# A change to a kernel

A Trainium2 kernel in Tile for eight cores. Each change is traced through the code before it is run; then its result is given, and at the end why.

## The inputs

From the reference program:

~~~python
kernel_name = 'mk_flamingo_gated_d1_seqx_r2_c312c7'
~~~

The reference program's inputs, by name, type and shape, before any split over the cores:

~~~text
x: bfloat16 [16, 224, 512]
ctx_1024: bfloat16 [16, 750, 512]
g_xattn: bfloat16 [1]
g_ffn: bfloat16 [1]
L0_xattn_Wq: bfloat16 [512, 512]
L0_xattn_Wk: bfloat16 [512, 512]
L0_xattn_Wv: bfloat16 [512, 512]
L0_xattn_Wo: bfloat16 [512, 512]
L0_ffn_w1: bfloat16 [8, 512, 2048]
L0_ffn_b1: bfloat16 [8, 2048]
L0_ffn_w2: bfloat16 [8, 2048, 512]
L0_ffn_b2: bfloat16 [8, 512]
~~~

## The kernel

This version passes the check below.

~~~python
import contextlib
import concourse.bass as bass
import concourse.tile as tile
from concourse import mybir
from concourse.masks import make_identity
from concourse.replica_groups import get_cc_xor_peer_info
BF = mybir.dt.bfloat16
F32 = mybir.dt.float32
AF = mybir.ActivationFunctionType
OP = mybir.AluOpType
ET = mybir.EngineType
D, H, DH, FF = 512, 16, 32, 2048
NB, T, S = 2, 224, 750
NT = 2
M = (128, 96)
KC, NKC = 125, 6
CYC = 0.5128
def input_shard_spec():
    e = ("core_a", "core_b", "hbm")
    return {
        "x": (e, None, None),
        "ctx_1024": (e, None, None),
        "L0_ffn_w1": (e, None, None),
        "L0_ffn_b1": (e, None),
        "L0_ffn_w2": (e, None, None),
        "L0_ffn_b2": (e, None),
    }
F0DMA = True
LOADS = "c0 wk0 x00 wk1 x01 c1 wq wv c3 cl x10 x11 wo b1 ga g b"
BEFORE = {"F": "D", "G": "F"}
ORDER = """
warm ident k000:637 ld_a00 st_a00 k010 ke000 rs_a00 k030 ke010 ld_a01 st_a01 k020 ke030 xn_a00 rs_a01 k011 ke020
xn_a01 tp_a00 ke011 k021 te_a00 tp_a01 ke021 k031 te_a01 k001 ke031 q00 ke001 q02 qe00 s000:348 qe02 q01 sig0000 v01
qe01 sig0001 s001 ve01 v05 sig0010 sig0011 k100 ve05 s002 cl ld_a10 st_a10 v12 sig0020 ld_a11 ke100 rs_a10 sig0021
s010 st_a11 v14 sig0101 ve12 rs_a11 sig0100 s011 ve14 v13 sig0110 xn_a10 xn_a11 te_a10 sig0111 k121 b1e ve13 te_a11
ld0 tg s012 ke121 q03 b2t sig0121 v04 qe03 sig0120 s020 ve04 k111 sig0201 ld1 q12 sig0200 ke111 s021 qe12 v03 sig0211
sig0210 s022 ve03 k101 sig0220 ld2 q10 sig0221 ke101 s030 qe10 v00 sig0300 sig0301 s031 ve00 v02 sig0310 ld3 sig0311
k110 ve02 s032 ke110 pv01 sig0320 pv02 sig0321 pve01 s100 pve02 pv00 sig1001 pv03 sig1000 pve00 s101 pve03 q11 sig1011
o01 qe11 sig1010 o00 oe01 st_f01 s102 v11 sig1020 oe00 rs_f01 sig1021 s110 ve11 k130 sig1100 st_f00 k120 sig1101 ke130
rs_f00 s111 ke120 v15 sig1111 xn_f01 xn_f00 x1b01 te_f01 sig1110 s112 ve15 te_f00 k131 sig1120 x1b00 shift0 q13
sig1121 ke131 s120 qe13 v10 enter sig1200 sig1201 s121 ve10 f00 sig1210 f05 sig1211 fe00 s122 fe05 f04 sig1221 sig1220
f02 fe04 s130 fe02 pv12 sig1301 pv10 sig1300 pve12 s131 pve10 f03 sig1311 sig1310 f01 fe03 s132 fe01 f07 sig1320
sig1321 pv11 fe07 ge2 pve11 pv13 ge0 f06 pve13 o10 fe06 ge1 o11 oe10 ge3 st_f10 yB0 yB1 oe11 rs_f10 yB2 yB3 st_f11 yA0
yeB rs_f11 xn_f10 yA1 sendB xn_f11 x1b10 tp_f11 yA2 te_f11 x1b11 tp_f10 yA3 te_f10 shift1 f14 yeA sendA f12 fe14 f13
fe12 f15 fe13 f16 fe15 f11 fe16 f17 fe11 f10 fe17 yC0 fe10 yC1 yC2 yC3 yD0 yeC yD1 yD2 sendC yD3 yF0 yeD sendD yF1 yE0
yE1 yF2 yF3 yE2 yeF yE3 sendF yG0 yeE yG1 sendE yG2 yG3 yeG sendG
"""
class Plan:
    def __init__(self):
        self.emit = {}
    def add(self, name, eng, dur, emit, **scheduling):
        self.emit[name] = emit
def kernel(tc: tile.TileContext, ins: dict, outs: list) -> None:
    nc = tc.nc
    out = outs[0]
    x_in, ctx_in = ins["x"], ins["ctx_1024"]
    wq, wk, wv, wo = (ins["L0_xattn_W" + c] for c in "qkvo")
    w1_in, b1_in, w2_in, b2_in = (ins["L0_ffn_" + c] for c in ("w1", "b1", "w2", "b2"))
    ctx_rows = ctx_in.rearrange("b s d -> (b s) d")
    st = contextlib.ExitStack()
    with st:
        sb = st.enter_context(tc.sbuf_pool(name="sb", bufs=1))
        rot = st.enter_context(tc.sbuf_pool(name="rot", bufs=2))
        pp = st.enter_context(tc.sbuf_pool(name="pp", bufs=4))
        gen = st.enter_context(tc.psum_pool(name="gen", bufs=2))
        scp = st.enter_context(tc.psum_pool(name="scp", bufs=3))
        ident = sb.tile([128, 128], BF, name="ident")
        warm = sb.tile([128, 512], BF, name="warm")
        wkT = sb.tile([128, 4, 512], BF, name="wkT")
        wqT = sb.tile([128, 4, 512], BF, name="wqT")
        wvT = sb.tile([128, 4, 512], BF, name="wvT")
        woT = sb.tile([128, 4, 512], BF, name="woT")
        ctxT = sb.tile([128, 4, 1504], BF, name="ctxT")
        ctxL = sb.tile([128, 4, 16], BF, name="ctxL")
        xs = [sb.tile([128, NT, D], BF, name=f"xs{b}") for b in range(NB)]
        w1 = sb.tile([128, 4, FF], BF, name="w1")
        w2 = sb.tile([128, 16, D], BF, name="w2")
        b1r = sb.tile([128, 16], BF, name="b1r")
        b1c = sb.tile([128, 16], F32, name="b1c")
        b2b = sb.tile([128, D], BF, name="b2b")
        b2t = sb.tile([128, D], F32, name="b2t")
        gb = sb.tile([128, 2], BF, name="gb")
        tg = sb.tile([128, 2], F32, name="tg")
        mhalf = sb.tile([128, 2], F32, name="mhalf")
        scr = sb.tile([128, 2], F32, name="scr")
        kT = sb.tile([128, 4, 1500], BF, name="kT")
        V = sb.tile([128, 12, D], BF, name="V")
        qT = [sb.tile([128, 4, T], BF, name=f"qT{b}") for b in range(NB)]
        xnT = [sb.tile([128, 4, T], BF, name=f"xnT{b}") for b in range(NB)]
        x2T = xnT
        oT = [sb.tile([128, 4, T], BF, name=f"oT{b}") for b in range(NB)]
        x1 = [[sb.tile([128, D], F32, name=f"x1_{b}{t}") for t in range(NT)] for b in range(NB)]
        x1g = [sb.tile([128, 384], F32, name=f"x1g{b}") for b in range(NB)]
        pre = sb.tile([128, 16, T], F32, name="pre", tag="preh")
        hT = [sb.tile([128, 16, T], BF, name="hT0"), None]
        groups = {"f": 1, "h": 2, "q": 4}
        pieces = [("A", 0, "f", 0, 512), ("B", 0, "h", 0, 256), ("C", 0, "q", 0, 128),
                  ("D", 1, "q", 0, 128), ("E", 1, "f", 0, 256), ("F", 1, "f", 256, 512), ("G", 1, "h", 0, 256)]
        first_tok = {"f": 0, "h": 128, "q": 192}
        evs = {p[0]: sb.tile([128, 8, p[4] - p[3]], BF, name="ev" + p[0]) for p in pieces}
        mm = nc.tensor.matmul
        P = Plan()
        live = {}
        tr = nc.sync.dma_start_transpose
        def xload(b, t):
            nc.sync.dma_start(out=xs[b][:M[t], t, :], in_=x_in[b, 128 * t:128 * t + M[t], :])
        def ctx(lo, hi):
            return lambda: tr(out=ctxT[:, :, lo:hi], in_=ctx_rows[lo:hi, :])
        def weight(to, src, lo=0, hi=D):
            return lambda: tr(out=to[:, :, lo:hi], in_=src[lo:hi, :])
        loads = dict(
            c0=(512, ctx(0, 512)), c1=(240, ctx(512, 752)), c3=(736, ctx(752, 1488)),
            wk0=(256, weight(wkT, wk, 0, 256)), wk1=(256, weight(wkT, wk, 256, 512)),
            wq=(512, weight(wqT, wq)), wv=(512, weight(wvT, wv)), wo=(512, weight(woT, wo)),
            cl=(16, lambda: tr(out=ctxL[:], in_=ctx_rows[1484:1500, :])),
            x00=(-128, lambda: xload(0, 0)), x01=(-96, lambda: xload(0, 1)), x10=(-128, lambda: xload(1, 0)), x11=(-96, lambda: xload(1, 1)),
            ga=(-20, lambda: nc.sync.dma_start(out=gb[:, 0:1], in_=ins["g_xattn"][:].unsqueeze(0).to_broadcast([128, 1]))),
            g=(-20, lambda: nc.sync.dma_start(out=gb[:, 1:2], in_=ins["g_ffn"][:].unsqueeze(0).to_broadcast([128, 1]))),
            b1=(16, lambda: tr(out=b1r[:], in_=b1_in[:, :].rearrange("a (c p) -> (a c) p", p=128))),
            b=(-128, lambda: nc.sync.dma_start(out=b2b[:], in_=b2_in[:, :].to_broadcast([128, D]))))
        arrive, end, was = {}, 1000, None
        for name in LOADS.split():
            rows, start = loads[name]
            start()
            end += {(1, 1): 280, (0, 1): 190, (1, 0): 105, (0, 0): 190}.get((was, rows > 0), 245)
            end += 3.5 * rows if rows > 0 else -2.85 * rows
            was = int(rows > 0)
            end += 700 if name == "cl" else 0
            arrive[name] = end + 950
        w1v = w1_in[0].rearrange("(c p) f -> p c f", p=128)
        w2v = w2_in[0].rearrange("(c p) d -> p c d", p=128)
        nc.vector.memset(warm[:], 0.0)
        nc.vector.memset(mhalf[:], -0.5)
        nc.scalar.activation(scr[:], mhalf[:], AF.Sigmoid)
        make_identity(nc, ident[:])
        def filler(w):
            cols = live.pop("fill", 0)
            while cols > 32:
                n = min(cols, 512)
                mm(w[:, 0:n], lhsT=warm[:, 0:128], rhs=warm[:, 0:n], start=True, stop=True)
                cols -= n
        def psum(key, shape, dt=F32):
            t = gen.tile(shape, dt, name="g_" + key, tag="gen")
            live[key] = t
            if dt is F32 and len(shape) == 2 and shape[1] == 512:
                filler(t)
            live.pop("fill", 0)
            return t
        def warmup():
            w = psum("warm", [128, 512])
            for _ in range(9):
                mm(w[:], lhsT=warm[:, 0:128], rhs=warm[:], start=True, stop=True)
        P.add("warm", "PE", 4200, warmup, prio=0, take={"gen": 1}, give={"gen": 1}, at=600)
        small = {}
        def ln(tag, src, b, t, deps, prio):
            m = M[t]
            def stats():
                s6 = rot.tile([m, 6], F32, name="s6_" + tag, tag="s6")
                mv = sb.tile([m, 2], F32, name="mv_" + tag)
                ve = sb.tile([m, 1], F32, name="ve_" + tag)
                small[tag] = dict(mv=mv, ve=ve)
                nc.vector.bn_stats(out=s6[:], in_=src())
                nc.vector.bn_aggr(out=mv[:], in_=s6[:])
                nc.vector.tensor_scalar(out=ve[:], in0=mv[:, 1:2], scalar1=1e-5, scalar2=None, op0=OP.add)
            P.add("st_" + tag, "DVE", 1000, stats, deps=deps, prio=prio)
            def rstd():
                r = sb.tile([m, 1], F32, name="rs_" + tag)
                small[tag]["rs"] = r
                nc.gpsimd.tensor_tensor(out=r[:], in0=small[tag]["ve"][:], in1=mhalf[:m, 0:1], op=OP.pow)
            P.add("rs_" + tag, "POOL", 505, rstd, deps=["st_" + tag], prio=prio)
            def norm():
                xn = rot.tile([m, D], BF, name="xn_" + tag, tag="xn")
                small[tag]["xn"] = xn
                nc.vector.tensor_scalar(out=xn[:], in0=src(), scalar1=small[tag]["mv"][:, 0:1],
                                        scalar2=small[tag]["rs"][:], op0=OP.subtract, op1=OP.mult)
            P.add("xn_" + tag, "DVE", 456, norm, deps=["rs_" + tag], prio=prio)
        def transposes(tag, dst, t, prio, by_dma):
            m, cols = M[t], slice(128 * t, 128 * t + M[t])
            if by_dma:
                P.add("te_" + tag, "SP", 100, lambda: nc.sync.dma_start_transpose(out=dst[:, :, cols], in_=small[tag]["xn"][:]),
                      deps=["xn_" + tag], prio=prio, lat=2900)
                return
            def pe():
                p = psum("T" + tag, [128, 4, m], BF)
                for k in range(4):
                    nc.tensor.transpose(p[:, k, :], small[tag]["xn"][:, k * 128:(k + 1) * 128], ident[:m, :m])
            P.add("tp_" + tag, "PE", 260, pe, deps=["xn_" + tag, "ident"], prio=prio, take={"gen": 1}, lat=200)
            def ev():
                nc.vector.tensor_copy(out=dst[:, :, cols], in_=live["T" + tag][:])
            P.add("te_" + tag, "DVE", 310, ev, deps=["tp_" + tag], prio=prio, give={"gen": 1})
        P.add("ident", "POOL", 10, lambda: None, prio=0, at=700)
        for n, (wt, wv_, lo) in enumerate(((w1, w1v, 0), (w1, w1v, 1), (w2, w2v, 0), (w2, w2v, 1))):
            def wload(n=n, wt=wt, wv_=wv_, lo=lo):
                cut = (slice(None), slice(None), slice(lo * 1024, lo * 1024 + 1024)) if n < 2 else (slice(None), slice(lo * 8, lo * 8 + 8))
                nc.sync.dma_start(out=wt[cut], in_=wv_[cut])
            P.add(f"ld{n}", "SP", 3180, wload, deps=[], after=["te_a11"] if n == 0 else [f"ld{n - 1}"], lat=2000)
        def gate():
            nc.scalar.activation(tg[:], gb[:], AF.Tanh)
        P.add("tg", "ACT", 300, gate, prio=3, at=arrive["g"])
        P.add("b1e", "DVE", 120, lambda: nc.vector.tensor_copy(out=b1c[:], in_=b1r[:]), prio=1, at=arrive["b1"])
        P.add("b2t", "POOL", 1534, lambda: nc.gpsimd.tensor_scalar(out=b2t[:], in0=b2b[:], scalar1=tg[:, 1:2], scalar2=None, op0=OP.mult),
              deps=["tg"], prio=3, at=arrive["b"])
        P.add("cl", "DVE", 120, lambda: nc.vector.tensor_copy(out=ctxT[:, :, 1488:1500], in_=ctxL[:, :, 4:16]), prio=2, at=arrive["cl"])
        for b in range(NB):
            for t in range(NT):
                tag = f"a{b}{t}"
                src = (lambda b=b, t=t: xs[b][:M[t], t, :])
                dep_at = arrive[f"x{b}{t}"]
                P.add(f"ld_{tag}", "POOL", 1, lambda: None, prio=0, at=dep_at, lat=0)
                ln(tag, src, b, t, [f"ld_{tag}"], 1 if b == 0 else 3)
                transposes(tag, xnT[b], t, 1 if b == 0 else 3.2, b == 1)
            for g in range(4):
                def qpe(b=b, g=g):
                    p = psum(f"q{b}{g}", [128, 512])
                    for k in range(4):
                        mm(p[:, 0:T], lhsT=wqT[:, k, g * 128:(g + 1) * 128], rhs=xnT[b][:, k, :], start=k == 0, stop=k == 3)
                def qev(b=b, g=g):
                    nc.vector.tensor_copy(out=qT[b][:, g, :], in_=live[f"q{b}{g}"][:, 0:T])
                P.add(f"q{b}{g}", "PE", 4 * T * CYC, qpe, deps=[f"te_a{b}{t}" for t in range(NT)],
                      prio=(1.5 if b == 0 else 4.0) + g * 0.2, at=arrive["wq"], take={"gen": 1}, lat=200)
                P.add(f"qe{b}{g}", "DVE", 298, qev, deps=[f"q{b}{g}"], prio=1.5, give={"gen": 1})
                for hf in range(2):
                    lo, hi = ((0, 512), (512, 750)) if b == 0 else ((750, 1125), (1125, 1500))
                    lo, hi = (lo, hi)[hf] if isinstance(lo, tuple) else (lo, hi)
                    early = b == 0
                    def kpe(b=b, g=g, hf=hf, lo=lo, hi=hi, early=early):
                        if early:
                            p = scp.tile([128, 2, 512], F32, name=f"k{b}{g}{hf}", tag="sc")[:, 0, :]
                            filler(p)
                            p = p[:, 0:hi - lo]
                            live[f"k{b}{g}{hf}"] = p
                        else:
                            p = psum(f"k{b}{g}{hf}", [128, hi - lo])
                        for k in range(4):
                            mm(p, lhsT=wkT[:, k, g * 128:(g + 1) * 128], rhs=ctxT[:, k, lo:hi], start=k == 0, stop=k == 3)
                    def kev(b=b, g=g, hf=hf, lo=lo, hi=hi, early=early):
                        src = live[f"k{b}{g}{hf}"]
                        if early:
                            nc.scalar.copy(out=kT[:, g, lo:hi], in_=src)
                        else:
                            nc.vector.tensor_copy(out=kT[:, g, lo:hi], in_=src[:])
                    at = max(arrive["wk0" if g < 2 else "wk1"], arrive[("c0", "c1")[hf] if b == 0 else ("c3", "cl")[hf]])
                    slots = {"sc": 2} if early else {"gen": 1}
                    P.add(f"k{b}{g}{hf}", "PE", 4 * (hi - lo) * (CYC if b or hf else 0.43), kpe, deps=["cl"] if b and hf else [],
                          prio=(1.6 if b == 0 else 4.0) + g * 0.2, at=at, take=slots, lat=200)
                    P.add(f"ke{b}{g}{hf}", "ACT" if early else "DVE", 370 if early else 455, kev, deps=[f"k{b}{g}{hf}"], prio=1.6 if b == 0 else 3, give=slots)
            for c in range(NKC):
                lo = b * S + c * KC
                def vpe(b=b, c=c, lo=lo):
                    p = psum(f"v{b}{c}", [128, D])
                    for k in range(4):
                        mm(p[:KC, :], lhsT=ctxT[:, k, lo:lo + KC], rhs=wvT[:, k, :], start=k == 0, stop=k == 3)
                def vev(b=b, c=c):
                    nc.vector.tensor_copy(out=V[:KC, b * NKC + c, :], in_=live[f"v{b}{c}"][:KC, :])
                P.add(f"v{b}{c}", "PE", 4 * D * CYC, vpe, deps=["cl"] if b else [], prio=2.9 if b == 0 else 4.9,
                      at=max(arrive["wv"], arrive["c1" if b == 0 else "c3"]), take={"gen": 1}, lat=200)
                P.add(f"ve{b}{c}", "DVE", 598, vev, deps=[f"v{b}{c}"], prio=3, give={"gen": 1})
        for b in range(NB):
            for g in range(4):
                for dc in range(3):
                    first = dc == 0
                    def spe(b=b, g=g, dc=dc, first=first):
                        if first:
                            live[f"pt{b}{g}"] = pp.tile([128, 4, NKC, T], BF, name=f"pt{b}{g}", tag="pt")
                        tl = [scp.tile([128, 2, 512], F32, name=f"s{b}{g}{dc}{i}", tag="sc") for i in range(2)]
                        live[f"s{b}{g}{dc}"] = tl
                        for j in range(2):
                            lo = b * S + (dc * 2 + j) * KC
                            for q in range(4):
                                mm(tl[q // 2][:KC, q % 2, j * T:(j + 1) * T],
                                   lhsT=kT[32 * q:32 * q + 32, g, lo:lo + KC], rhs=qT[b][32 * q:32 * q + 32, g, :],
                                   start=True, stop=True, tile_position=(32 * q, 0))
                    deps = [f"qe{b}{g}", f"ke{b}{g}0"] + ([f"ke{b}{g}1"] if dc else [])
                    if b == 0 and dc == 0:
                        deps = [f"qe{b}{g}", f"ke{b}{g}0"]
                    P.add(f"s{b}{g}{dc}", "PE", 230, spe, deps=deps, prio=0.0, lat=200,
                          take={"sc": 4, **({"pt": 1} if first else {})}, mode="row",
                          after=[live["prev_s"]] if "prev_s" in live else [])
                    live["prev_s"] = f"s{b}{g}{dc}"
                    for i in range(2):
                        def sig(b=b, g=g, dc=dc, i=i):
                            nc.scalar.activation(live[f"pt{b}{g}"][:KC, 2 * i:2 * i + 2, 2 * dc:2 * dc + 2, :].rearrange("p h c q -> p h (c q)"),
                                                 live[f"s{b}{g}{dc}"][i][:KC, :, 0:2 * T], AF.Sigmoid, scale=DH ** -0.5)
                        P.add(f"sig{b}{g}{dc}{i}", "ACT", 798, sig, deps=[f"s{b}{g}{dc}"], prio=5 + b, give={"sc": 2})
                def pv(b=b, g=g):
                    p = psum(f"pv{b}{g}", [128, T])
                    for c in range(NKC):
                        for q in range(4):
                            hd = (4 * g + q) * DH
                            mm(p[32 * q:32 * q + 32, :], lhsT=V[:KC, b * NKC + c, hd:hd + DH],
                               rhs=live[f"pt{b}{g}"][:KC, q, c, :], start=c == 0, stop=c == NKC - 1, tile_position=(0, 32 * q))
                def pve(b=b, g=g):
                    nc.vector.tensor_copy(out=oT[b][:, g, :], in_=live[f"pv{b}{g}"][:])
                nxt = 4 * b + g + 1
                P.add(f"pv{b}{g}", "PE", 690, pv, deps=[f"sig{b}{g}{dc}{i}" for dc in range(3) for i in range(2)] + [f"ve{b}{c}" for c in range(NKC)],
                      prio=-1, after=[f"s{nxt // 4}{nxt % 4}1"] if nxt < 8 else [], take={"gen": 1}, give={"pt": 1}, mode="col", lat=200)
                P.add(f"pve{b}{g}", "DVE", 298, pve, deps=[f"pv{b}{g}"], prio=1, give={"gen": 1})
            for t in range(NT):
                m = M[t]
                def ope(b=b, t=t, m=m):
                    p = psum(f"o{b}{t}", [128, D])
                    for g in range(4):
                        mm(p[:m, :], lhsT=oT[b][:, g, 128 * t:128 * t + m], rhs=woT[:, g, :], start=g == 0, stop=g == 3)
                def oev(b=b, t=t, m=m):
                    nc.vector.scalar_tensor_tensor(out=x1[b][t][:m, :], in0=live[f"o{b}{t}"][:m, :], scalar=tg[:m, 0:1],
                                                   in1=xs[b][:m, t, :], op0=OP.mult, op1=OP.add)
                P.add(f"o{b}{t}", "PE", 4 * D * CYC, ope, deps=[f"pve{b}{g}" for g in range(4)] + ["tg"], prio=1.0,
                      at=arrive["wo"], take={"gen": 1}, lat=200)
                P.add(f"oe{b}{t}", "DVE", 663, oev, deps=[f"o{b}{t}"], prio=0.5, give={"gen": 1})
                tag = f"f{b}{t}"
                ln(tag, (lambda b=b, t=t, m=m: x1[b][t][:m, :]), b, t, [f"oe{b}{t}"], 0.6)
                transposes(tag, x2T[b], t, 0.8, F0DMA and b == 0)
                P.add(f"x1b{b}{t}", "POOL", 1217, lambda b=b, t=t, m=m: nc.gpsimd.tensor_tensor(
                    out=x1[b][t][:m, :], in0=x1[b][t][:m, :], in1=b2t[:m, :], op=OP.add), deps=[f"xn_{tag}", "b2t"], prio=5)
            def shift(b=b):
                for h in range(2):
                    nc.sync.dma_start(out=x1g[b][64 * h:64 * h + 64, 0:256], in_=x1[b][1][0:64, 256 * h:256 * h + 256])
                for q in range(4):
                    nc.sync.dma_start(out=x1g[b][32 * q:32 * q + 32, 256:384], in_=x1[b][1][64:96, 128 * q:128 * q + 128])
            P.add(f"shift{b}", "SP", 600, shift, deps=[f"x1b{b}1"], prio=1, lat=3000)
            for fp in range(8):
                def f1(b=b, fp=fp):
                    p = psum(f"f{b}{fp}", [128, 2, T])
                    for j in range(2):
                        f = 2 * fp + j
                        for k in range(4):
                            mm(p[:, j, :], lhsT=w1[:, k, f * 128:(f + 1) * 128], rhs=x2T[b][:, k, :], start=k == 0, stop=k == 3)
                P.add(f"f{b}{fp}", "PE", 8 * T * CYC, f1, deps=[f"te_f{b}{t}" for t in range(NT)] + ["ld0" if fp < 4 else "ld1"], prio=5.0 + b + 0.01 * fp, take={"gen": 1}, lat=200)
                if b == 0:
                    def fe(b=b, fp=fp):
                        for j in range(2):
                            f = 2 * fp + j
                            nc.vector.tensor_scalar(out=pre[:, f, :], in0=live[f"f{b}{fp}"][:, j, :], scalar1=b1c[:, f:f + 1], scalar2=None, op0=OP.add)
                    P.add(f"fe{b}{fp}", "DVE", 716, fe, deps=[f"f{b}{fp}", "b1e"], prio=4, give={"gen": 1})
                else:
                    def fe(b=b, fp=fp):
                        if hT[b] is None:
                            hT[b] = sb.tile([128, 16, T], BF, name="hT1", tag="preh")
                        for j in range(2):
                            f = 2 * fp + j
                            nc.scalar.activation(hT[b][:, f, :], live[f"f{b}{fp}"][:, j, :], AF.Gelu_apprx_tanh, bias=b1c[:, f:f + 1])
                    P.add(f"fe{b}{fp}", "ACT", 662, fe, deps=[f"f{b}{fp}", "b1e"], after=["ge3"], prio=7, give={"gen": 1})
            if b == 0:
                for i in range(4):
                    def ge(i=i):
                        nc.scalar.activation(hT[0][:, 4 * i:4 * i + 4, :], pre[:, 4 * i:4 * i + 4, :], AF.Gelu_apprx_tanh)
                    P.add(f"ge{i}", "ACT", 840 + (1300 if i == 0 else 0), ge, deps=[f"fe0{fp}" for fp in (2 * i, 2 * i + 1)], after=["sig1321"], prio=0)
        for c, (key, b, grp, lo, hi) in enumerate(pieces):
            w, split = hi - lo, groups[grp]
            n, tok = 128 // split, first_tok[grp]
            for kq in range(4):
                def f2(kq=kq, key=key, b=b, lo=lo, hi=hi, w=w, split=split, n=n, tok=tok):
                    if kq == 0:
                        psum("y" + key, [128, w])
                    p = live["y" + key]
                    for f in range(4 * kq, 4 * kq + 4):
                        for q in range(split):
                            at = dict(tile_position=(0, n * q)) if split > 1 else {}
                            mm(p[n * q:n * q + n, :], lhsT=hT[b][:, f, tok:tok + n], rhs=w2[:, f, D // split * q + lo:D // split * q + hi],
                               start=f == 0, stop=f == 15, **at)
                deps = ["ld2" if kq < 2 else "ld3"]
                deps += [f"ge{i}" for i in range(kq + 1)] if b == 0 else [f"fe1{fp}" for fp in range(2 * kq + 2)]
                after = [f"y{key}{kq - 1}"] if kq else [f"y{BEFORE[key]}3"] if key in BEFORE else []
                P.add(f"y{key}{kq}", "PE", 4 * w * CYC, f2, deps=deps, after=after, prio=7.0 + c - 0.01 * kq,
                      take={"gen": 1} if kq == 0 else None, lat=200 if kq == 3 else 0, mode=None if split == 1 else split)
            def yev(key=key, b=b, grp=grp, lo=lo, hi=hi):
                to = evs[key][:, 0, :]
                res = {"f": x1[b][0], "h": x1g[b], "q": x1g[b][:, 256:384]}[grp][:, lo:hi]
                nc.vector.scalar_tensor_tensor(out=to, in0=live["y" + key][:], scalar=tg[:, 1:2], in1=res, op0=OP.mult, op1=OP.add)
            P.add(f"ye{key}", "DVE", 130 + 1.04 * w, yev, deps=[f"y{key}3", f"x1b{b}0" if grp == "f" else f"shift{b}"], prio=0.3, give={"gen": 1})
        allout = out.rearrange("(r b) t d -> b t r d", b=NB)
        sem_of = {p[0]: n for n, p in enumerate(pieces)}
        def collect():
            if "cc" not in live:
                live["cc"] = st.enter_context(tc.collective(replica_groups=[list(range(8))],
                                                            shared_outs=[e[:] for e in evs.values()], sems=len(pieces)))
            return live["cc"]
        def store(key, b, grp, lo, hi):
            split = groups[grp]
            n, tok = 128 // split, first_tok[grp]
            last = key == pieces[-1][0]
            for q in range(split):
                col = D // split * q
                for i in range(2 if last else 1):
                    m = n // 2 if last else n
                    (nc.scalar if last and i else nc.sync).dma_start(
                        out=allout[b, tok + m * i:tok + m * i + m, :, col + lo:col + hi], in_=evs[key][n * q + m * i:n * q + m * i + m, :, :])
        P.add("enter", "POOL", 200, collect, at=40000, after=["te_a11", "te_f00", "te_f01"] if F0DMA else ["te_a11"], prio=0)
        for n, piece in enumerate(pieces):
            key = piece[0]
            def send(n=n, key=key, piece=piece):
                cc = collect()
                sem = cc.sems[sem_of[key]]
                ev = evs[key]
                for arm in tc.SwitchCoreId([ET.Pool, ET.SP] + [ET.Activation] * (key == pieces[-1][0]), n=512):
                    r = arm.logical % 8
                    if r:
                        to = get_cc_xor_peer_info(arm.logical, r, node_id_4=arm.node_id_4)
                        cc.remote_dma(ev[:, r, :], ev[:, 0, :], remote_sem=sem, pid=to.peer_pid,
                                      routing_id=to.peer_routing_id, dma_engine_mask=to.peer_dma_mask)
                    else:
                        inc = 0
                        if n == 0:
                            cc.wait_entry_barrier(synchronizes=[ev[:]])
                        for q in range(1, 8):
                            back = get_cc_xor_peer_info(arm.logical + q, q, node_id_4=arm.node_id_4)
                            inc += bin(back.peer_dma_mask).count("1")
                        cc.wait_inc(sem, inc, acquire=[ev[:]])
                        store(*piece)
            P.add(f"send{key}", "POOL", 300, send, deps=[f"ye{key}", "enter"], prio=1, lat=1520 + 5.08 * (piece[4] - piece[3]))
            P.add(f"store{key}", "DMA", 4 * (piece[4] - piece[3]) * (2 if piece[4] - piece[3] < 256 else 1) * 364 // 256, lambda: None, deps=[f"send{key}"])
        with tc.manual_schedule(engines={ET.PE, ET.Activation, ET.DVE, ET.Pool, ET.SP}):
            for item in ORDER.split():
                name, _, cols = item.partition(":")
                if cols:
                    live["fill"] = int(cols)
                P.emit[name]()
~~~

## The check

Each version is built for the chip and then run in the instruction-level simulator with its race detector on. The run must end, and the outputs must be finite and agree with the reference within bounds. A version can fail by a data race, a semaphore race, a deadlock, NaN or inf, wrong values, a read of memory that it has not written, or a refusal by the build. The simulator fills memory that was never written with NaN and refuses most reads of bytes that still belong to an earlier tile. Tile gives a tile its slot at its first write; tiles of one tag take their slots in the order in which the code first writes them, while other ready work may be reordered; a deadlock over slots is found when the kernel is built.

## Change 1, to the kernel above

~~~diff
--- before.py
+++ after.py
@@ -28,28 +28,76 @@
 F0DMA = True
 LOADS = "c0 wk0 x00 wk1 x01 c1 wq wv c3 cl x10 x11 wo b1 ga g b"
 BEFORE = {"F": "D", "G": "F"}
-ORDER = """
-warm ident k000:637 ld_a00 st_a00 k010 ke000 rs_a00 k030 ke010 ld_a01 st_a01 k020 ke030 xn_a00 rs_a01 k011 ke020
-xn_a01 tp_a00 ke011 k021 te_a00 tp_a01 ke021 k031 te_a01 k001 ke031 q00 ke001 q02 qe00 s000:348 qe02 q01 sig0000 v01
-qe01 sig0001 s001 ve01 v05 sig0010 sig0011 k100 ve05 s002 cl ld_a10 st_a10 v12 sig0020 ld_a11 ke100 rs_a10 sig0021
-s010 st_a11 v14 sig0101 ve12 rs_a11 sig0100 s011 ve14 v13 sig0110 xn_a10 xn_a11 te_a10 sig0111 k121 b1e ve13 te_a11
-ld0 tg s012 ke121 q03 b2t sig0121 v04 qe03 sig0120 s020 ve04 k111 sig0201 ld1 q12 sig0200 ke111 s021 qe12 v03 sig0211
-sig0210 s022 ve03 k101 sig0220 ld2 q10 sig0221 ke101 s030 qe10 v00 sig0300 sig0301 s031 ve00 v02 sig0310 ld3 sig0311
-k110 ve02 s032 ke110 pv01 sig0320 pv02 sig0321 pve01 s100 pve02 pv00 sig1001 pv03 sig1000 pve00 s101 pve03 q11 sig1011
-o01 qe11 sig1010 o00 oe01 st_f01 s102 v11 sig1020 oe00 rs_f01 sig1021 s110 ve11 k130 sig1100 st_f00 k120 sig1101 ke130
-rs_f00 s111 ke120 v15 sig1111 xn_f01 xn_f00 x1b01 te_f01 sig1110 s112 ve15 te_f00 k131 sig1120 x1b00 shift0 q13
-sig1121 ke131 s120 qe13 v10 enter sig1200 sig1201 s121 ve10 f00 sig1210 f05 sig1211 fe00 s122 fe05 f04 sig1221 sig1220
-f02 fe04 s130 fe02 pv12 sig1301 pv10 sig1300 pve12 s131 pve10 f03 sig1311 sig1310 f01 fe03 s132 fe01 f07 sig1320
-sig1321 pv11 fe07 ge2 pve11 pv13 ge0 f06 pve13 o10 fe06 ge1 o11 oe10 ge3 st_f10 yB0 yB1 oe11 rs_f10 yB2 yB3 st_f11 yA0
-yeB rs_f11 xn_f10 yA1 sendB xn_f11 x1b10 tp_f11 yA2 te_f11 x1b11 tp_f10 yA3 te_f10 shift1 f14 yeA sendA f12 fe14 f13
-fe12 f15 fe13 f16 fe15 f11 fe16 f17 fe11 f10 fe17 yC0 fe10 yC1 yC2 yC3 yD0 yeC yD1 yD2 sendC yD3 yF0 yeD sendD yF1 yE0
-yE1 yF2 yF3 yE2 yeF yE3 sendF yG0 yeE yG1 sendE yG2 yG3 yeG sendG
-"""
 class Plan:
     def __init__(self):
-        self.emit = {}
-    def add(self, name, eng, dur, emit, **scheduling):
-        self.emit[name] = emit
+        self.tasks = []
+        self.by = {}
+        self.pools = {}
+    def pool(self, name, n):
+        self.pools[name] = n
+    def add(self, name, eng, dur, emit, deps=(), prio=5.0, lat=160, take=None, give=None, at=0, mode=None, after=()):
+        t = dict(name=name, eng=eng, dur=dur, emit=emit, deps=list(deps), prio=prio, lat=lat,
+                 take=take or {}, give=give or {}, at=at, mode=mode, after=list(after), n=len(self.tasks))
+        self.tasks.append(t)
+        self.by[name] = t
+        return name
+    def order(self):
+        left = list(self.tasks)
+        free = {}
+        avail = dict(self.pools)
+        back = []
+        mode = None
+        done = {}
+        out = []
+        now = 0.0
+        while left:
+            for ev in [b for b in back if b[0] <= now]:
+                avail[ev[1]] += ev[2]
+                back.remove(ev)
+            progressed = False
+            for eng in sorted({t["eng"] for t in left}):
+                if free.get(eng, 0) > now:
+                    continue
+                best = None
+                for t in left:
+                    if t["eng"] != eng or t["at"] > now:
+                        continue
+                    if any(d not in done or done[d] > now for d in t["deps"]):
+                        continue
+                    if any(a not in done for a in t["after"]):
+                        continue
+                    if any(avail[p] < k for p, k in t["take"].items()):
+                        continue
+                    if best is None or (t["prio"], t["n"]) < (best["prio"], best["n"]):
+                        best = t
+                if best is None:
+                    continue
+                t = best
+                for p, k in t["take"].items():
+                    avail[p] -= k
+                dur = t["dur"]
+                if eng == "PE":
+                    m = t["mode"]
+                    if m != mode:
+                        dur += 109
+                    mode = m
+                end = now + dur
+                free[eng] = end
+                done[t["name"]] = end + t["lat"]
+                for p, k in t["give"].items():
+                    back.append((end + 165, p, k))
+                t["start"] = now
+                out.append(t)
+                left.remove(t)
+                progressed = True
+            if progressed:
+                continue
+            nxt = [v for v in free.values() if v > now] + [v for v in done.values() if v > now]
+            nxt += [b[0] for b in back if b[0] > now] + [t["at"] for t in left if t["at"] > now]
+            if not nxt:
+                raise RuntimeError("stuck: %s" % [t["name"] for t in left][:20])
+            now = min(nxt)
+        return out
 def kernel(tc: tile.TileContext, ins: dict, outs: list) -> None:
     nc = tc.nc
     out = outs[0]
@@ -65,7 +113,7 @@
         gen = st.enter_context(tc.psum_pool(name="gen", bufs=2))
         scp = st.enter_context(tc.psum_pool(name="scp", bufs=3))
         ident = sb.tile([128, 128], BF, name="ident")
-        warm = sb.tile([128, 512], BF, name="warm")
+        warm = sb.tile([128, 192], BF, name="warm")
         wkT = sb.tile([128, 4, 512], BF, name="wkT")
         wqT = sb.tile([128, 4, 512], BF, name="wqT")
         wvT = sb.tile([128, 4, 512], BF, name="wvT")
@@ -90,16 +138,25 @@
         x2T = xnT
         oT = [sb.tile([128, 4, T], BF, name=f"oT{b}") for b in range(NB)]
         x1 = [[sb.tile([128, D], F32, name=f"x1_{b}{t}") for t in range(NT)] for b in range(NB)]
-        x1g = [sb.tile([128, 384], F32, name=f"x1g{b}") for b in range(NB)]
         pre = sb.tile([128, 16, T], F32, name="pre", tag="preh")
         hT = [sb.tile([128, 16, T], BF, name="hT0"), None]
         groups = {"f": 1, "h": 2, "q": 4}
         pieces = [("A", 0, "f", 0, 512), ("B", 0, "h", 0, 256), ("C", 0, "q", 0, 128),
                   ("D", 1, "q", 0, 128), ("E", 1, "f", 0, 256), ("F", 1, "f", 256, 512), ("G", 1, "h", 0, 256)]
         first_tok = {"f": 0, "h": 128, "q": 192}
-        evs = {p[0]: sb.tile([128, 8, p[4] - p[3]], BF, name="ev" + p[0]) for p in pieces}
+        wide = [sb.tile([128, 8, D], BF, name="wide0"), None]
+        half = [sb.tile([128, 8, 256], BF, name=f"half{i}") for i in range(2)]
+        narrow = [sb.tile([96, 8, D], BF, name=f"narrow{b}") for b in range(NB)]
+        def landing(piece):
+            key, b, grp, lo, hi = piece
+            if grp != "f":
+                return narrow[b][0:64, :, :] if grp == "h" else narrow[b][64:96, :, :]
+            return wide[0][:] if b == 0 else half[lo // 256][:]
         mm = nc.tensor.matmul
         P = Plan()
+        P.pool("gen", 2)
+        P.pool("sc", 6)
+        P.pool("pt", 4)
         live = {}
         tr = nc.sync.dma_start_transpose
         def xload(b, t):
@@ -136,7 +193,7 @@
         def filler(w):
             cols = live.pop("fill", 0)
             while cols > 32:
-                n = min(cols, 512)
+                n = min(cols, 192)
                 mm(w[:, 0:n], lhsT=warm[:, 0:128], rhs=warm[:, 0:n], start=True, stop=True)
                 cols -= n
         def psum(key, shape, dt=F32):
@@ -148,8 +205,8 @@
             return t
         def warmup():
             w = psum("warm", [128, 512])
-            for _ in range(9):
-                mm(w[:], lhsT=warm[:, 0:128], rhs=warm[:], start=True, stop=True)
+            for _ in range(24):
+                mm(w[:, 0:192], lhsT=warm[:, 0:128], rhs=warm[:], start=True, stop=True)
         P.add("warm", "PE", 4200, warmup, prio=0, take={"gen": 1}, give={"gen": 1}, at=600)
         small = {}
         def ln(tag, src, b, t, deps, prio):
@@ -312,12 +369,6 @@
                 transposes(tag, x2T[b], t, 0.8, F0DMA and b == 0)
                 P.add(f"x1b{b}{t}", "POOL", 1217, lambda b=b, t=t, m=m: nc.gpsimd.tensor_tensor(
                     out=x1[b][t][:m, :], in0=x1[b][t][:m, :], in1=b2t[:m, :], op=OP.add), deps=[f"xn_{tag}", "b2t"], prio=5)
-            def shift(b=b):
-                for h in range(2):
-                    nc.sync.dma_start(out=x1g[b][64 * h:64 * h + 64, 0:256], in_=x1[b][1][0:64, 256 * h:256 * h + 256])
-                for q in range(4):
-                    nc.sync.dma_start(out=x1g[b][32 * q:32 * q + 32, 256:384], in_=x1[b][1][64:96, 128 * q:128 * q + 128])
-            P.add(f"shift{b}", "SP", 600, shift, deps=[f"x1b{b}1"], prio=1, lat=3000)
             for fp in range(8):
                 def f1(b=b, fp=fp):
                     p = psum(f"f{b}{fp}", [128, 2, T])
@@ -345,7 +396,8 @@
                     def ge(i=i):
                         nc.scalar.activation(hT[0][:, 4 * i:4 * i + 4, :], pre[:, 4 * i:4 * i + 4, :], AF.Gelu_apprx_tanh)
                     P.add(f"ge{i}", "ACT", 840 + (1300 if i == 0 else 0), ge, deps=[f"fe0{fp}" for fp in (2 * i, 2 * i + 1)], after=["sig1321"], prio=0)
-        for c, (key, b, grp, lo, hi) in enumerate(pieces):
+        for c, piece in enumerate(pieces):
+            key, b, grp, lo, hi = piece
             w, split = hi - lo, groups[grp]
             n, tok = 128 // split, first_tok[grp]
             for kq in range(4):
@@ -363,36 +415,34 @@
                 after = [f"y{key}{kq - 1}"] if kq else [f"y{BEFORE[key]}3"] if key in BEFORE else []
                 P.add(f"y{key}{kq}", "PE", 4 * w * CYC, f2, deps=deps, after=after, prio=7.0 + c - 0.01 * kq,
                       take={"gen": 1} if kq == 0 else None, lat=200 if kq == 3 else 0, mode=None if split == 1 else split)
-            def yev(key=key, b=b, grp=grp, lo=lo, hi=hi):
-                to = evs[key][:, 0, :]
-                res = {"f": x1[b][0], "h": x1g[b], "q": x1g[b][:, 256:384]}[grp][:, lo:hi]
-                nc.vector.scalar_tensor_tensor(out=to, in0=live["y" + key][:], scalar=tg[:, 1:2], in1=res, op0=OP.mult, op1=OP.add)
-            P.add(f"ye{key}", "DVE", 130 + 1.04 * w, yev, deps=[f"y{key}3", f"x1b{b}0" if grp == "f" else f"shift{b}"], prio=0.3, give={"gen": 1})
+            def yev(key=key, b=b, lo=lo, hi=hi, split=split, n=n, tok=tok, to=landing(piece)):
+                y, t, row = live["y" + key], tok // 128, tok % 128
+                w = hi - lo
+                for q in range(split):
+                    cols = slice(w * q, w * q + w) if split > 1 else slice(0, w)
+                    res = x1[b][t][row:row + n, w * q:w * q + w] if split > 1 else x1[b][t][:, lo:hi]
+                    nc.vector.scalar_tensor_tensor(out=to[:, 0, cols], in0=y[n * q:n * q + n, :], scalar=tg[n * q:n * q + n, 1:2],
+                                                   in1=res, op0=OP.mult, op1=OP.add)
+            P.add(f"ye{key}", "DVE", (130 + 1.04 * w) * split, yev, deps=[f"y{key}3", f"x1b{b}{0 if grp == 'f' else 1}"], prio=0.3, give={"gen": 1})
         allout = out.rearrange("(r b) t d -> b t r d", b=NB)
         sem_of = {p[0]: n for n, p in enumerate(pieces)}
         def collect():
             if "cc" not in live:
                 live["cc"] = st.enter_context(tc.collective(replica_groups=[list(range(8))],
-                                                            shared_outs=[e[:] for e in evs.values()], sems=len(pieces)))
+                                                            shared_outs=[e[:] for e in [wide[0]] + half + narrow], sems=len(pieces)))
             return live["cc"]
         def store(key, b, grp, lo, hi):
-            split = groups[grp]
-            n, tok = 128 // split, first_tok[grp]
-            last = key == pieces[-1][0]
-            for q in range(split):
-                col = D // split * q
-                for i in range(2 if last else 1):
-                    m = n // 2 if last else n
-                    (nc.scalar if last and i else nc.sync).dma_start(
-                        out=allout[b, tok + m * i:tok + m * i + m, :, col + lo:col + hi], in_=evs[key][n * q + m * i:n * q + m * i + m, :, :])
+            n, tok = 128 // groups[grp], first_tok[grp]
+            lo, hi = (lo, hi) if grp == "f" else (0, D)
+            nc.sync.dma_start(out=allout[b, tok:tok + n, :, lo:hi], in_=landing((key, b, grp, lo, hi)))
         P.add("enter", "POOL", 200, collect, at=40000, after=["te_a11", "te_f00", "te_f01"] if F0DMA else ["te_a11"], prio=0)
         for n, piece in enumerate(pieces):
             key = piece[0]
             def send(n=n, key=key, piece=piece):
                 cc = collect()
                 sem = cc.sems[sem_of[key]]
-                ev = evs[key]
-                for arm in tc.SwitchCoreId([ET.Pool, ET.SP] + [ET.Activation] * (key == pieces[-1][0]), n=512):
+                ev = landing(piece)
+                for arm in tc.SwitchCoreId([ET.Pool, ET.SP], n=512):
                     r = arm.logical % 8
                     if r:
                         to = get_cc_xor_peer_info(arm.logical, r, node_id_4=arm.node_id_4)
@@ -401,17 +451,24 @@
                     else:
                         inc = 0
                         if n == 0:
-                            cc.wait_entry_barrier(synchronizes=[ev[:]])
+                            cc.wait_entry_barrier(synchronizes=[ev])
                         for q in range(1, 8):
                             back = get_cc_xor_peer_info(arm.logical + q, q, node_id_4=arm.node_id_4)
                             inc += bin(back.peer_dma_mask).count("1")
-                        cc.wait_inc(sem, inc, acquire=[ev[:]])
+                        cc.wait_inc(sem, inc, acquire=[ev])
                         store(*piece)
             P.add(f"send{key}", "POOL", 300, send, deps=[f"ye{key}", "enter"], prio=1, lat=1520 + 5.08 * (piece[4] - piece[3]))
             P.add(f"store{key}", "DMA", 4 * (piece[4] - piece[3]) * (2 if piece[4] - piece[3] < 256 else 1) * 364 // 256, lambda: None, deps=[f"send{key}"])
+        order = P.order()
         with tc.manual_schedule(engines={ET.PE, ET.Activation, ET.DVE, ET.Pool, ET.SP}):
-            for item in ORDER.split():
-                name, _, cols = item.partition(":")
-                if cols:
-                    live["fill"] = int(cols)
-                P.emit[name]()
+            end = 0.0
+            for t in order:
+                if t["eng"] == "PE":
+                    idle = t["start"] - end
+                    if 0 < end < 12000 and idle > 150:
+                        live["fill"] = int(0.9 * idle / CYC)
+                    end = t["start"] + t["dur"]
+                t["emit"]()
+        [print("PLAN", t["name"], t["eng"], round(t["start"]), round(t["dur"])) for t in order]
+        live["plan_end"] = max(t["start"] + t["dur"] for t in order)
+        print("plan: PE busy %.1f us, end %.1f us" % (sum(t["dur"] for t in order if t["eng"] == "PE") / 1e3, live["plan_end"] / 1e3))
~~~

### Trace

1. The diff, hunk by hunk.
 - `ORDER` is removed. `Plan` now stores tasks with deps, pools and times, and `order()` computes the emission order.
 - `warm` shrinks from 512 to 192 columns.
 - `x1g` goes. The seven `evs` tiles become `wide[0]` [128,8,512], `half` 2×[128,8,256] and `narrow` 2×[96,8,512], reached through `landing`.
 - Pools gen 2, sc 6 and pt 4 are declared to the planner.
 - `filler` steps by 192 columns. `warmup` runs 24 matmuls of 192 columns.
 - `shift` (SP DMAs) is removed.
 - `yev` becomes `split` instructions on partition slices.
 - `shared_outs` names five tiles. `store` becomes one DMA. The Activation arm is dropped. Barrier and wait now take `landing` views.
 - The emission loop derives `fill` from planned idle time and prints the plan.

2. Does `order()` get stuck or emit an order that blocks slots? Takers debit `avail`, and givers return slots only 165 after their end, so a taker is listed after the evictor that frees its slot. sc has 6 units: `s…` takes 4 and each of its two `sig` tasks gives 2; an early k takes and gives 2. This matches `scp` bufs=3 at two banks each (6 banks), plus gen 2 banks, 8 in all. Every name in `after` (among them `te_a11`, `sig1321`, `ge3`, `y…3`, `s…1`) is still added, and no dep names `shift` any more. Could `yA0` and `yB0` hold both gen slots while `f07` still needs one? The f0 tasks have prio 5.0x against 7 and above. Whenever a slot is free and an f task is ready, f wins. For b=1 the f tasks have 6.0x against `yD0` at about 10. `yA`, `yB` and `yC` need only ge tasks, so they finish and release the slots that `tp_f1x` needs. The planner is not shown to stall.

3. SBUF bytes per partition, with 32-byte padding:
 - ident 256 and warm 384: 640.
 - Four attention weights 16384: 17024.
 - ctxT 12032 and ctxL 128: 29184.
 - xs 4096: 33280.
 - w1 and w2 32768: 66048.
 - b1r and b1c 96, b2b 1024, b2t 2048: 69216.
 - gb, tg, mhalf and scr 4×32: 69344.
 - kT 12000 and V 12288: 93632.
 - qT, xnT and oT 10752: 104384.
 - x1 8192: 112576.
 - pre 14336 and hT0 7168: 134080.
 - Landings 8192+8192+16384 = 32768: 166848.
 - pp 4×10752 = 43008: 209856.
 - rot 2×(32+1024) = 2112: 211968.
 - 24 small LN tiles at 32: 212736.

 The limit is 224 KiB less 16 KiB, or 212992. It fits with 256 bytes left. The old warm size would have overflowed by 384 bytes, so the shrink is load-bearing. `hT1` shares tag `preh` and is smaller than `pre`.

4. Filler: `warm[:, 0:n]` has n ≤ 192, within [128,192]. The filler target is a 512-column F32 tile, one bank. The data matmuls that follow use `start=k == 0`, so stale sums are not accumulated. If an `s` task gets `fill`, it stays in `live` until the next `psum`, which consumes or discards it. `warmup` writes `w[:, 0:192]` with 192 moving columns, so shapes agree.

5. Who writes `landing` before it is read, and do values line up?
 - Piece B (h): w=256, split=2, n=64, tok=128, so t=1 and row=0. Output columns 0:256 then 256:512 of `narrow[0][0:64, 0]`. f2 put w2 columns 256q..256q+256 into PSUM partitions 64q. Residual is `x1[0][1][0:64, 256q:…]`. Right.
 - Piece C (q): w=128, n=32, row=64. Output is `narrow[0][64:96]` and residual `x1[0][1][64:96, 128q:…]`, within M[1]=96. Right.
 - Piece F: `half[256 // 256]` is half[1], residual columns 256:512. Right.
 - Stores for h and q write columns 0:512 from [64,8,512] and [32,8,512]. Shapes match.

6. Overlap: B and C share `narrow[0]`, D and G share `narrow[1]`, on disjoint partitions 0:64 and 64:96. Each piece keeps its own semaphore `cc.sems[sem_of[key]]`, and `acquire=[ev]` covers exactly the view that `store` reads. No landing bytes are reused. `inc` still sums the peers' mask popcounts. How `remote_dma` divides 32 or 64 partitions among engines is not printed.

7. Removed waits: `shift` ordered `x1b` before `ye`. Now `ye` reads x1 directly with dep `x1b{b}1`, and the in-place GpSimd add and DVE read are tracked on the same tile. The Activation arm leaves along with its only use, `nc.scalar.dma_start` in store. The transposes `te_a11`, `te_f00` and `te_f01` still precede `enter`, so DMA transposes stay ahead of remote traffic in emission.

8. Are the new `yev` operands legal? The call is `scalar_tensor_tensor` with `in0=y[n*q:…]` (PSUM), `scalar=tg[n*q:n*q+n, 1:2]` (SBUF) and `in1=res` (SBUF). Start partitions:
 - f: tg 0, x1 0. Equal.
 - h, q=0: tg 0, x1 0. Equal.
 - h, q=1: tg 64, x1 0. Differ.
 - q group: tg 0, 32, 64, 96 against x1 at 64. Only q=2 agrees.

 In the Trainium skill, "VectorE: DVE Perf Modes" says the compiler back end compares the start partitions of the SBUF inputs of `scalar_tensor_tensor`, pointer scalar included, and refuses with NCC_IBIR297 when they differ. The exemption is for a pointer scalar in PSUM, and `tg` is `sb.tile(...)`. The old code had all of these at partition 0, because `x1g` was laid out by DMA to match. That alignment is gone.

9. Is it also a hang? The hang rule needs two SBUF tensor inputs. Here in0 is in PSUM and the scalar is not a tensor input, so no hang arises. The values would be right if the instruction were accepted, since `tg` holds the same gate in every partition.

10. Weighing: schedule, space (256 bytes spare), shapes and landing regions all close. The one rule broken is the operand rule in step 8, met on every schedule at the second slice of piece B and in pieces C, D and G. It comes at build time, before any simulation. The remaining doubt is whether this build runs that back-end check. If it does not, nothing else found would stop the version. The forecast is a refusal by the build, held with moderate confidence.

Verdict before the run: the build refuses it (chance of passing: 47 in 100).

### Result

The version passed the check.

## Why change 1 passed

A near version was refused by the build:

~~~text
ValueError: Not enough space for pool "pp" with 42 kb per partition, max_allocated=0 in MemoryType.SB. There was 41.96875 kb per partition left
Pool allocated at kernel.py:132
~~~

From that version to this one:

~~~diff
--- before.py
+++ after.py
@@ -114,5 +114,5 @@
         scp = st.enter_context(tc.psum_pool(name="scp", bufs=3))
         ident = sb.tile([128, 128], BF, name="ident")
-        warm = sb.tile([128, 256], BF, name="warm")
+        warm = sb.tile([128, 192], BF, name="warm")
         wkT = sb.tile([128, 4, 512], BF, name="wkT")
         wqT = sb.tile([128, 4, 512], BF, name="wqT")
@@ -194,5 +194,5 @@
             cols = live.pop("fill", 0)
             while cols > 32:
-                n = min(cols, 256)
+                n = min(cols, 192)
                 mm(w[:, 0:n], lhsT=warm[:, 0:128], rhs=warm[:, 0:n], start=True, stop=True)
                 cols -= n
@@ -206,6 +206,6 @@
         def warmup():
             w = psum("warm", [128, 512])
-            for _ in range(18):
-                mm(w[:, 0:256], lhsT=warm[:, 0:128], rhs=warm[:], start=True, stop=True)
+            for _ in range(24):
+                mm(w[:, 0:192], lhsT=warm[:, 0:128], rhs=warm[:], start=True, stop=True)
         P.add("warm", "PE", 4200, warmup, prio=0, take={"gen": 1}, give={"gen": 1}, at=600)
         small = {}
~~~

The tightest place is SBUF space for `pp`. It needs 4 slots × 10752 bytes = 43008, the message's 42 kb. The near version had 41.96875 kb left, which is 42976 bytes, 32 too few. Its only allocation difference is `warm`: [128, 256] BF takes 512 bytes per partition, while `warm = sb.tile([128, 192], BF, name="warm")` takes 384. The 128 bytes gained leave 43104 for `pp`, 96 more than needed. The deciding rule, that a pool must fit in what is left, comes from the message.

The change itself makes space tight. The removed `evs` took 28672 bytes and `x1g` 3072, 31744 together. `wide`, `half` and `narrow` take 32768, so 1024 more, and `warm` repays 640.

The smaller tile is also read within its width: `n = min(cols, 192)` and `mm(w[:, 0:192], lhsT=warm[:, 0:128], rhs=warm[:], start=True, stop=True)` match it.

Without `shift`, each slice of `yev` reads rows of `x1[b][t]` whose start partition can differ from that of `tg`. The build and the simulator accepted this. That settles nothing about the chip (not run).

The trace in hindsight. Step 10 went wrong. Step 8 found correctly that `scalar=tg[n * q:n * q + n, 1:2]` and `in1=res` start at different partitions, and that the page has the compiler back end refuse such a pair. Step 10 named the doubt whether this build runs that comparison, yet forecast a refusal. The run shows no refusal, so the result and the page "VectorE: DVE Perf Modes" disagree here, or this check does not run that test. The same page's `hold_next` describes a pointer scalar and another input of the same memory in different quadrants as something that only holds the next instruction. That was a sign against giving the refusal so much weight. Step 8 also left the output's start partition unexamined.

Step 3 added the listed tiles correctly but claimed 256 spare bytes. By its sum the 256-column `warm` would fit with 128 spare, yet the message shows it 32 short. So 160 bytes are missing from its total or its limit; their source is not printed. The spare is 96, and the old `warm` would be 544 over, not 384.

Step 2 says that `yA`, `yB` and `yC` need only ge tasks; they also need `ld2` or `ld3`. Step 4 says that a leftover `fill` waits for the next `psum`; the `filler(p)` call of an early k takes it too, if that comes first.

To carry over. When a change swaps SBUF tiles and shrinks another to make room, compute the byte difference against a version known to fit or fail, because an absolute sum can miss bytes, here 160. When a slice moves a pointer scalar's start partition away from an SBUF input's, weigh a documented compiler refusal as a risk and not as a certainty of this check.
